# A change to a kernel

A Trainium2 kernel in Tile for eight cores. Each change is traced through the code before it is run; then its result is given, and at the end why.

## The inputs

From the reference program:

~~~python
kernel_name = 'mk_conv_preact_d2_conv_nhwc32_4b165c'
def setup_float32(seed: int = 0):
    np.random.seed(seed)
    _w = jnp.asarray
    def _rec_inputs():
        import jax
        import jax.numpy as jnp
        _gk = jax.random.key(0)
        x = -0.0002928 + 1 * jax.random.normal(jax.random.fold_in(_gk, 1), (16, 256, 32, 32), jnp.float32)
        return x
    x = _rec_inputs()
    def _L0_conv_setup():
        import jax, jax.numpy as jnp
        import numpy as np
        B, C, W, H = (16, 256, 32, 32)
        HEADS = 4
        key = jax.random.key(0)
        ks = jax.random.split(key, 9)
        d = C // HEADS
        return {'x': jax.random.normal(ks[0], (B, C, W, H), jnp.float32), 'Wq': jax.random.normal(ks[1], (C, C), jnp.float32) * 0.05, 'bq': jax.random.normal(ks[2], (C,), jnp.float32) * 0.05, 'Wk': jax.random.normal(ks[3], (C, C), jnp.float32) * 0.05, 'bk': jax.random.normal(ks[4], (C,), jnp.float32) * 0.05, 'Wv': jax.random.normal(ks[5], (C, C), jnp.float32) * 0.05, 'bv': jax.random.normal(ks[6], (C,), jnp.float32) * 0.05, 'rel_h': jax.random.normal(ks[7], (1, HEADS, d, 1, H), jnp.float32), 'rel_w': jax.random.normal(ks[8], (1, HEADS, d, W, 1), jnp.float32)}
    _L0_conv_all = _L0_conv_setup()
    _L0_conv_in = {k: v for k, v in _L0_conv_all.items() if k in ('Wq', 'bq', 'Wk', 'bk', 'Wv', 'bv', 'rel_h', 'rel_w', )}
    del _L0_conv_all
    def _L1_conv_setup():
        import jax, jax.numpy as jnp
        import numpy as np
        B, C, W, H = (16, 256, 32, 32)
        HEADS = 4
        key = jax.random.key(0)
        ks = jax.random.split(key, 9)
        d = C // HEADS
        return {'x': jax.random.normal(ks[0], (B, C, W, H), jnp.float32), 'Wq': jax.random.normal(ks[1], (C, C), jnp.float32) * 0.05, 'bq': jax.random.normal(ks[2], (C,), jnp.float32) * 0.05, 'Wk': jax.random.normal(ks[3], (C, C), jnp.float32) * 0.05, 'bk': jax.random.normal(ks[4], (C,), jnp.float32) * 0.05, 'Wv': jax.random.normal(ks[5], (C, C), jnp.float32) * 0.05, 'bv': jax.random.normal(ks[6], (C,), jnp.float32) * 0.05, 'rel_h': jax.random.normal(ks[7], (1, HEADS, d, 1, H), jnp.float32), 'rel_w': jax.random.normal(ks[8], (1, HEADS, d, W, 1), jnp.float32)}
    _L1_conv_all = _L1_conv_setup()
    _L1_conv_in = {k: v for k, v in _L1_conv_all.items() if k in ('Wq', 'bq', 'Wk', 'bk', 'Wv', 'bv', 'rel_h', 'rel_w', )}
    del _L1_conv_all
    return {
        "x": x,
        "L0_conv_Wq": _L0_conv_in["Wq"],
        "L0_conv_bq": _L0_conv_in["bq"],
        "L0_conv_Wk": _L0_conv_in["Wk"],
        "L0_conv_bk": _L0_conv_in["bk"],
        "L0_conv_Wv": _L0_conv_in["Wv"],
        "L0_conv_bv": _L0_conv_in["bv"],
        "L0_conv_rel_h": _L0_conv_in["rel_h"],
        "L0_conv_rel_w": _L0_conv_in["rel_w"],
        "L1_conv_Wq": _L1_conv_in["Wq"],
        "L1_conv_bq": _L1_conv_in["bq"],
        "L1_conv_Wk": _L1_conv_in["Wk"],
        "L1_conv_bk": _L1_conv_in["bk"],
        "L1_conv_Wv": _L1_conv_in["Wv"],
        "L1_conv_bv": _L1_conv_in["bv"],
        "L1_conv_rel_h": _L1_conv_in["rel_h"],
        "L1_conv_rel_w": _L1_conv_in["rel_w"],
    }
def setup_inputs():
    return {k: jnp.asarray(v).astype(jnp.bfloat16) for k, v in setup_float32(0).items()}
~~~

## The kernel

This version passes the check below. Parts that the changes do not touch are left out, as marked.

~~~python
import concourse.bass as bass
import concourse.tile as tile
from concourse import mybir
from concourse.libnrt import PhysicalAddress, get_dma_mask_from_physical, logical_to_physical_core_id
BF = mybir.dt.bfloat16
F32 = mybir.dt.float32
I32 = mybir.dt.int32
ALU = mybir.AluOpType
AF = mybir.ActivationFunctionType
AX = mybir.AxisListType
ET = mybir.EngineType
NB = 2
HEADS, D = 4, 64
N = 1024
CT = 2
GROUPS = 16
PARTS = ((0, 512), (512, 256), (768, 256))
N_ARMS = 256
EPS = 1e-5
RECIP_LO, RECIP_HI = 1e-34, 1e25
WV_NORM = 100.0
CHECKS = 16 * 8 + 4
LNAMES = ("L0_conv_", "L1_conv_")
def input_shard_spec():
    return {"x": (("core_a", "core_b", "hbm"), None, None, None)}
class Net:
    def __init__(self, tc, ins, outs, fast, tag):
        self.tc, self.nc, self.ins, self.outs = tc, tc.nc, ins, outs
        self.fast, self.tag = fast, tag
        self.xh, self.vt, self.x1, self.zt, self.pt, self.ot, self.av = {}, {}, {}, {}, {}, {}, {}
        self.outt, self.ab, self.sq, self.gtmp = {}, {}, {}, {}
    def pools(self, stack):
        tc, t = self.tc, self.tag
        e = stack.enter_context
        self.const = e(tc.tile_pool(name=t + "const", bufs=1))
        self.work = e(tc.tile_pool(name=t + "work", bufs=2))
        PS = bass.MemoryType.PSUM
        self.ps_s = e(tc.tile_pool(name=t + "pss", bufs=2, space=PS))
        self.ps_av = e(tc.tile_pool(name=t + "psav", bufs=2, space=PS))
        self.ps_m = e(tc.tile_pool(name=t + "psm", bufs=2, space=PS))
    def load(self):
        nc, ins, cp = self.nc, self.ins, self.const
        self.x = [cp.tile([128, CT, N], BF, name=f"x{b}") for b in range(NB)]
        xin = ins["x"].rearrange("b (k p) w h -> b p k (w h)", p=128)
        nc.sync.dma_start(out=self.x[0][:, 0, :], in_=xin[0, :, 0, :])
        nc.scalar.dma_start(out=self.x[0][:, 1, 0:512], in_=xin[0, :, 1, 0:512])
        nc.sync.dma_start(out=self.x[0][:, 1, 512:N], in_=xin[0, :, 1, 512:N])
        nc.scalar.preload_act_table_set("natural_log_exp_and_others")
        self.wn = {(l, w): cp.tile([128, CT, 256], BF, name=f"wn{l}{w}") for l in range(2) for w in "qkv"}
        self.bqk16 = cp.tile([128, 2, HEADS], BF, name="bqk16")
        self.bv16 = cp.tile([128, 2, CT], BF, name="bv16")
        self.b0 = cp.tile([96, 2, D], BF, name="b0")
        self.rh = cp.tile([64, 2, HEADS, 32], BF, name="rh")
        self.rw = cp.tile([64, 2, HEADS, 32], BF, name="rw")
        def weight(l, w, q):
            q.dma_start(out=self.wn[l, w][:], in_=ins[LNAMES[l] + "W" + w].rearrange("(k p) c -> p k c", p=128))
        def rels(l, q):
            q.dma_start(out=self.rh[:, l], in_=ins[LNAMES[l] + "rel_h"].rearrange("a e d b h -> d (a e) (b h)"))
            q.dma_start(out=self.rw[:, l], in_=ins[LNAMES[l] + "rel_w"].rearrange("a e d w b -> d (a e) (w b)"))
        def biases(l, q):
            L = LNAMES[l]
            with nc.allow_non_contiguous_dma(reason="bias columns"):
                q.dma_start(out=self.bqk16[0:64, l], in_=ins[L + "bq"].rearrange("(e d) -> d e", d=D))
                q.dma_start(out=self.bqk16[64:128, l], in_=ins[L + "bk"].rearrange("(e d) -> d e", d=D))
                q.dma_start(out=self.bv16[:, l], in_=ins[L + "bv"].rearrange("(k p) -> p k", p=128))
        weight(0, "q", nc.sync)
        weight(0, "k", nc.sync)
        rels(0, nc.sync)
        for i, w in enumerate("qk"):
            nc.sync.dma_start(out=self.b0[64:96, i], in_=ins[LNAMES[0] + "b" + w][0:D].unsqueeze(0).to_broadcast([32, D]))
        weight(0, "v", nc.sync)
        nc.sync.dma_start(out=self.x[1][:], in_=xin[1])
        for l in range(2):
            biases(l, nc.sync)
        rels(1, nc.sync)
        for w in "qkv":
            weight(1, w, nc.sync)
        self.busy = cp.tile([128, 512], BF, name="busy")
        self.ident = cp.tile([128, 128], BF, name="ident")
        self.ones = cp.tile([128, 128], F32, name="ones")
        self.ones16 = cp.tile([128, 128], BF, name="ones16")
        self.eps = cp.tile([128, 1], F32, name="eps")
        self.zero = cp.tile([128, GROUPS], F32, name="zero")
        self.half = cp.tile([128, GROUPS], F32, name="half")
        nc.gpsimd.memset(self.half[:], -0.5)
        nc.vector.memset(self.busy[:], 0.0)
        nc.vector.memset(self.ident[:], 0.0)
        nc.gpsimd.affine_select(out=self.ident[:], in_=self.ident[:], compare_op=ALU.not_equal, fill=1.0,
                                base=0, pattern=[[-1, 128]], channel_multiplier=1)
        nc.vector.memset(self.ones16[:], 1.0)
        nc.vector.memset(self.ones[:], 1.0)
        nc.vector.memset(self.eps[:], EPS)
        nc.vector.memset(self.zero[:], 0.0)
        self.bqk = [cp.tile([128, HEADS], F32, name=f"bqk{l}") for l in range(2)]
        self.bv = [cp.tile([128, CT], F32, name=f"bv{l}") for l in range(2)]
        self.R = cp.tile([128, CHECKS], F32, name="recips")
        self.wz = [cp.tile([128, CT, HEADS, 128], BF, name=f"wz{l}") for l in range(2)]
        self.wv = [cp.tile([128, CT, 256], BF, name=f"wv{l}") for l in range(2)]
        self.y = [[cp.tile([128, 32, 32], BF, name=f"y{l}{h}") for h in range(HEADS)] for l in range(2)]
        self.st = {}
    def bias_casts(self, l):
        nc = self.nc
        nc.gpsimd.tensor_copy(self.bqk[l][:], self.bqk16[:, l])
        nc.gpsimd.tensor_copy(self.bv[l][:], self.bv16[:, l])
    def first_head(self):
        nc, cp, wk, x = self.nc, self.const, self.work, self.x[0]
        self.onehot = cp.tile([96, 32], BF, name="onehot")
        oneg = cp.tile([128, GROUPS], F32, name="oneg")
        gmean = cp.tile([128, 4, GROUPS, 2], F32, name="gmean")
        eye32 = cp.tile([32, 32], F32, name="eye32")
        with nc.allow_low_precision("one-hot"):
            nc.vector.tensor_reduce(self.onehot[:], self.ident[0:96].rearrange("p (a h) -> p h a", a=4), axis=AX.X,
                                    op=ALU.add)
        nc.vector.tensor_reduce(oneg[:], self.ident[:].rearrange("p (a g t) -> p g a t", a=4, t=2), axis=AX.XY,
                                op=ALU.add)
        nc.vector.tensor_scalar(gmean[:], oneg[:].unsqueeze(1).unsqueeze(3).to_broadcast([128, 4, GROUPS, 2]),
                                1.0 / (2 * 32 * 256), None, op0=ALU.mult)
        nc.vector.tensor_copy(eye32[:], self.ident[0:32, 0:32])
        sums = self.ps_av.tile([128, 2, 32], F32, name="tsums", tag="av")
        s = wk.tile([128, 2], F32, name="tsum", tag="tsum")
        def add_up(i, src, k, cs=range(8)):
            for c in cs:
                nc.tensor.matmul(sums[:, i], src[:, c * 128:(c + 1) * 128], self.ones16[:, 0:32],
                                 start=i == 0 and k == 0 and c == 0, stop=k == CT - 1 and c == 7,
                                 skip_group_check=True)
        sq = [wk.tile([128, N], BF, name=f"sqb{k}", tag=f"sqb{k}", bufs=1) for k in range(CT)]
        for c in (slice(0, 512), slice(512, 768)):
            nc.scalar.activation(sq[0][:, c], x[:, 0, c], AF.Square)
        for k, c in ((0, slice(768, N)), (1, slice(0, 512)), (1, slice(512, N))):
            nc.vector.tensor_tensor(sq[k][:, c], x[:, k, c], x[:, k, c], op=ALU.mult)
        early = self.ps_av.tile([128, 512], F32, name="early", tag="av")
        def warm(ps, *widths):
            for n in widths:
                nc.tensor.matmul(ps[:, 0:n], self.busy[:, 0:128], self.busy[:, 0:n], start=True, stop=True)
        warm(early, 512, 512, 512, 512, 256)
        add_up(0, x[:, 0], 0)
        warm(early, 512)
        add_up(0, x[:, 1], 1, range(4))
        add_up(1, sq[0], 0, (6, 7, 0, 1, 2, 3))
# ... lines 140 to 143 left out
        nc.vector.tensor_copy(s[:], sums[:, :, 0])
        self.wtrans(0, "q", "s", (0,))
        self.wtrans(0, "k", "v", (0,))
        cps = self.ps_av.tile([128, 2], F32, name="cps", tag="av")
        nc.tensor.matmul(cps[:], gmean[:].rearrange("p a g t -> p (a g t)"), s[:], start=True, stop=True)
        wsp = self.ps_av.tile([64, 128], F32, name="wsp", tag="av")
        for k in range(CT):
            nc.tensor.matmul(wsp[:], self.ones16[:, 0:64], self.wz[0][:, k, 0, :], start=k == 0, stop=k == CT - 1)
        zps = []
        for hf in range(2):
            c = slice(hf * 512, hf * 512 + 512)
            zps.append(self.ps_s.tile([128, 512], F32, name=f"zps0{hf}", tag="s"))
            for k in range(CT):
                nc.tensor.matmul(zps[hf][:], self.wz[0][:, k, 0, :], x[:, k, c], start=k == 0, stop=False)
        evacs = self.wtrans(0, "q", "s", (1,), True) + self.wtrans(0, "k", "s", (1,), True)
        co = wk.tile([128, 8], F32, name="co", tag="co")
        nc.scalar.activation(co[:, 1:2], cps[:, 0:1], AF.Square)
        nc.vector.scalar_tensor_tensor(co[:, 2:3], cps[:, 1:2], co[:, 1:2], self.zero[:, 0:1], op0=ALU.subtract,
                                       op1=ALU.max)
        mean = wk.tile([128, 1], F32, name="mean", tag="mean")
        nc.vector.tensor_copy(mean[:], cps[:, 0:1])
        wsb = wk.tile([64, 128], F32, name="wsb", tag="wsb")
        fold = wk.tile([96, 128], BF, name="fold", tag="fold")
        nc.vector.tensor_scalar(wsb[:], wsp[:], mean[0:64], -1.0, op0=ALU.mult, op1=ALU.mult)
        nc.vector.tensor_copy(fold[0:64], wsb[:])
        nc.vector.tensor_tensor(fold[32:64], wsb[32:64], fold[32:64], op=ALU.subtract)
        nc.scalar.activation(co[:, 3:4], co[:, 2:3], AF.Ln, bias=self.eps[:])
        nc.scalar.activation(co[:, 5:6], co[:, 3:4], AF.Exp, scale=-0.5)
        nc.scalar.activation(co[:, 4:5], co[:, 3:4], AF.Exp, scale=0.5)
        diag = wk.tile([32, 2, 32], F32, name="diag", tag="diag")
        nc.scalar.activation(diag[:, 0], eye32[:], AF.Copy, scale=co[0:32, 5:6])
        nc.scalar.activation(fold[64:96], self.b0[64:96].rearrange("p a d -> p (a d)"), AF.Copy, scale=co[64:96, 4:5])
        nc.vector.scalar_tensor_tensor(co[:, 6:7], mean[:], -1.0, co[:, 5:6], op0=ALU.mult, op1=ALU.mult)
        ab = [cp.tile([128, 32], F32, name=f"ab0{i}") for i in range(2)]
        rps = [self.ps_av.tile([128, 32], F32, name=f"rps{i}", tag="av") for i in range(2)]
        nc.tensor.matmul(rps[0][:], self.ones[0:32], diag[:, 0], start=True, stop=True)
        nc.scalar.copy(ab[0][:], rps[0][:])
        nc.scalar.activation(diag[:, 1], eye32[:], AF.Copy, scale=co[0:32, 6:7])
        for f in evacs:
            f()
        self.zt[0] = wk.tile([128, N], BF, name="z", tag="z", bufs=3)
        z = self.zt[0]
        yf = self.y[0][0][64:128].rearrange("p w h -> p (w h)")
        v3 = "p (w h) -> p w h"
        for hf in range(2):
            nc.tensor.matmul(zps[hf][:], fold[:], self.onehot[:].unsqueeze(1).to_broadcast([96, 16, 32]), start=False,
                             stop=True)
        nc.tensor.matmul(rps[1][:], self.ones[0:32], diag[:, 1], start=True, stop=True)
        late = self.ps_av.tile([128, 512], F32, name="late", tag="av")
        warm(late, 512, 512)
        vevacs = self.wtrans(0, "v", "s", (0, 1), True)
        for hf in range(2):
            c = slice(hf * 512, hf * 512 + 512)
            nc.vector.tensor_tensor(z[:, c].rearrange(v3, h=32), zps[hf][:].rearrange(v3, h=32),
                                    ab[0][:].unsqueeze(1).to_broadcast([128, 16, 32]), op=ALU.mult)
            if hf == 0:
                nc.scalar.copy(ab[1][:], rps[1][:])
            (nc.scalar.copy if hf == 0 else nc.vector.tensor_copy)(yf[:, c], z[0:64, c])
        for f in vevacs:
            f()
        self.ab[0] = [ab[i][:].unsqueeze(1) for i in range(2)]
    def rel(self, l, h):
        shp = [64, 32, 32]
        self.nc.gpsimd.tensor_tensor(
            self.y[l][h][0:64], self.rh[:, l, h, :].unsqueeze(1).to_broadcast(shp),
            self.rw[:, l, h, :].unsqueeze(2).to_broadcast(shp), op=ALU.add)
    def wtrans(self, l, w, eng, kos=(0, 1), later=False):
        nc = self.nc
        evacs = []
        cp = nc.vector.tensor_copy if eng == "v" else nc.scalar.copy
        for ko in kos:
            ps = self.ps_m.tile([128, CT, 128], BF, name="wps", tag="m")
            for kc in range(CT):
                nc.tensor.transpose(ps[:, kc, :], self.wn[l, w][:, ko, kc * 128:(kc + 1) * 128], self.ident[:])
            if w == "v":
                dst, src = self.wv[l][:, :, ko * 128:(ko + 1) * 128], ps[:]
            else:
                o = 0 if w == "q" else 64
                dst, src = self.wz[l][:, :, 2 * ko:2 * ko + 2, o:o + 64], ps[:].rearrange("c k (e d) -> c k e d", d=D)
            evacs.append(lambda dst=dst, src=src: cp(dst, src))
            if not later:
                evacs.pop()()
        return evacs
    def gn_src(self, b, l):
        return self.x[b] if l == 0 else self.x1[b]
    def gn_square(self, b, l, k):
        x = self.gn_src(b, l)[:, k, :]
        sq = self.sq[b, k] = self.work.tile([128, N], F32, name="sq", tag="sq")
        self.nc.gpsimd.tensor_tensor(sq[:], x, x, op=ALU.mult)
    def gn_sums(self, b, l, k):
        nc, wk = self.nc, self.work
        x = self.gn_src(b, l)[:, k, :]
        if k == 0:
            self.st[b] = wk.tile([128, CT, 2, GROUPS], F32, name="st", tag="st")
        nc.vector.tensor_reduce(self.st[b][:, k, 0], x.rearrange("p (w g t) -> p g w t", g=GROUPS, t=2), axis=AX.XY,
                                op=ALU.add)
    def gn_squares(self, b, k):
        self.nc.vector.tensor_reduce(self.st[b][:, k, 1],
                                     self.sq[b, k][:].rearrange("p (w g t) -> p g w t", g=GROUPS, t=2), axis=AX.XY,
                                     op=ALU.add)
    def gn_both(self, b):
        pool, st = self.nc.gpsimd, self.st[b]
        both = self.work.tile([128, 2, GROUPS], F32, name="gboth", tag="gboth")
        self.both = [self.work.tile([128, 2, GROUPS], BF, name=f"gpair{i}", tag=f"gpair{i}") for i in range(2)]
        pool.tensor_tensor(both[:], st[:, 0], st[:, 1], op=ALU.add)
        pool.tensor_copy(self.both[0][:], both[:])
        pool.tensor_tensor(self.both[1][:], both[:], self.both[0][:], op=ALU.subtract)
    def gn_coef(self, b):
        nc, wk, st = self.nc, self.work, self.st[b]
        both = self.both
        ps = self.ps_m.tile([128, 2, GROUPS], F32, name="gnps", tag="m")
        for i in range(2):
            nc.tensor.matmul(ps[:], self.ones16[:], both[i][:], start=i == 0, stop=i == 1)
        m = wk.tile([128, 2, GROUPS], F32, name="gm", tag="gm")
        v = wk.tile([128, GROUPS], F32, name="gv", tag="gv")
        ab = wk.tile([128, 2, GROUPS], F32, name="gab", tag="gab")
        nc.vector.tensor_scalar(m[:], ps[:], 1.0 / (2 * 32 * 256), None, op0=ALU.mult)
        nc.vector.tensor_tensor(v[:], m[:, 0], m[:, 0], op=ALU.mult)
        nc.vector.tensor_tensor(v[:], m[:, 1], v[:], op=ALU.subtract)
        nc.vector.tensor_scalar(v[:], v[:], 0.0, EPS, op0=ALU.max, op1=ALU.add)
        self.gn = m, v, ab
    def gn_coef2(self, b):
        nc = self.nc
        m, v, ab = self.gn
        nc.gpsimd.tensor_tensor(ab[:, 0], v[:], self.half[:], op=ALU.pow)
        nc.gpsimd.tensor_tensor(ab[:, 1], m[:, 0], ab[:, 0], op=ALU.mult)
        nc.gpsimd.tensor_tensor(ab[:, 1], self.zero[:], ab[:, 1], op=ALU.subtract)
        self.ab[b] = [ab[:, i].unsqueeze(1).unsqueeze(3) for i in range(2)]
    def gn_apply(self, b, l, hf, parts=((0, 0), (0, 1), (1, 0), (1, 1)), sub=slice(0, 512)):
        nc, wk = self.nc, self.work
        x = self.gn_src(b, l)
        if hf == 0 and parts[0] == (0, 0) and sub.start == 0:
            self.xh[b] = wk.tile([128, CT, N], BF, name="xh", tag="xh", bufs=2)
        xh = self.xh[b]
        a, o = self.ab[b]
        if len(a.shape) == 4:
            view, shp = (lambda t: t.rearrange("p (w g t) -> p w g t", g=GROUPS, t=2)), [128, (sub.stop - sub.start) // 32, GROUPS, 2]
        else:
            view, shp = (lambda t: t.rearrange("p (w h) -> p w h", h=32)), [128, (sub.stop - sub.start) // 32, 32]
        c = slice(hf * 512 + sub.start, hf * 512 + sub.stop)
        for k, add in parts:
            e1 = nc.gpsimd if k else nc.vector
            if add:
                e1.tensor_tensor(view(xh[:, k, c]), view(self.gtmp[k][:, sub]), o.to_broadcast(shp), op=ALU.add)
            else:
                self.gtmp[k] = wk.tile([128, 512], F32, name="gtmp", tag=f"gtmp{k}", bufs=2)
                e1.tensor_tensor(view(self.gtmp[k][:, sub]), view(x[:, k, c]), a.to_broadcast(shp), op=ALU.mult)
    def projz(self, t, width=512):
        nc = self.nc
        b, l, h = self.unit(t)
        tiles = {}
        def step(half, c, k):
            if c == 0 and k == 0:
                if half == 0:
                    self.zt[t] = self.work.tile([128, N], BF, name="z", tag="z", bufs=3)
                tiles[half] = self.ps_m.tile([128, 512], F32, name="zps", tag="m")
            z, ps = self.zt[t], tiles[half]
            nc.tensor.matmul(ps[:, c:c + width], self.wz[l][:, k, h, :],
                             self.xh[b][:, k, half * 512 + c:half * 512 + c + width], start=k == 0, stop=k == CT - 1)
            if c + width == 512 and k == CT - 1:
                cols = slice(half * 512, half * 512 + 512)
                nc.vector.tensor_scalar(z[:, cols], ps[:], self.bqk[l][:, h:h + 1], None, op0=ALU.add)
                yf = self.y[l][h][64:128].rearrange("p w h -> p (w h)")
                nc.vector.tensor_copy(yf[:, cols], z[0:64, cols])
        return [lambda a=(half, c, k): step(*a) for half in range(2) for c in range(0, 512, width) for k in range(CT)]
    def projv(self, b, l):
        nc = self.nc
        tiles = {}
        def step(j):
            jp, i = j // 2, j % 2
            if j == 0:
                v = self.work.tile([128, 8, HEADS, D + 1], BF, name="vt", tag="vt", bufs=2)
                nc.gpsimd.memset(v[:, :, :, D:D + 1], 1.0)
                self.vt[b] = v
            if i == 0:
                tiles[jp] = self.ps_m.tile([128, 2, HEADS, D], F32, name="vps", tag="m")
            ps = tiles[jp]
            for k in range(CT):
                nc.tensor.matmul(ps[:, i].rearrange("p e d -> p (e d)"), self.xh[b][:, k, j * 128:(j + 1) * 128],
                                 self.wv[l][:, k, :], start=k == 0, stop=k == CT - 1)
            if i == 1:
                nc.vector.tensor_copy(self.vt[b][:, 2 * jp:2 * jp + 2, :, 0:D], ps[:])
        return [lambda j=j: step(j) for j in range(8)]
    def unit(self, t):
        b, l = ((0, 0), (1, 0), (0, 1), (1, 1))[t // 4]
        return b, l, t % 4
    def score(self, t, j):
        nc = self.nc
        b, l, h = self.unit(t)
        if j == 0:
            self.pt[t] = self.work.tile([128, 8, N], BF, name="pt", tag="pt", bufs=3)
        ps = self.ps_s.tile([128, N], F32, name="sps", tag="s")
        yf = self.y[l][h][:].rearrange("p w h -> p (w h)")
        for i in range(2):
            c = slice(i * 512, i * 512 + 512)
            nc.tensor.matmul(ps[:, c], self.zt[t][:, j * 128:(j + 1) * 128], yf[:, c], start=True, stop=True)
        nc.scalar.activation(self.pt[t][:, j], ps[:], AF.Exp)
    def score_last(self, t, s):
        nc = self.nc
        b, l, h = self.unit(t)
        if s == 0:
            self.pt[t] = self.work.tile([128, 8, N], BF, name="pt", tag="pt", bufs=3)
# ... lines 346 to 349 left out
        ps = self.ps_s.tile([128, blocks, w], F32, name="sps", tag="s")
        q = self.y[l][h][:].rearrange("p w h -> p (w h)")[:, c0:c0 + w]
        for i in range(blocks):
            nc.tensor.matmul(ps[:, i], self.zt[t][:, (j0 + i) * 128:(j0 + i + 1) * 128], q, start=True, stop=True)
        step = blocks // 2 if s == 7 else blocks
        for i in range(0, blocks, step):
            nc.scalar.activation(self.pt[t][:, j0 + i:j0 + i + step, c0:c0 + w], ps[:, i:i + step], AF.Exp)
    def score_safe(self, t, m):
        nc, wk = self.nc, self.work
        b, l, h = self.unit(t)
        if m == 0:
            self.pt[t] = wk.tile([128, 8, N], BF, name="pt", tag="pt", bufs=3)
        ps = self.ps_s.tile([128, N], F32, name="sps", tag="s")
        yf = self.y[l][h][:].rearrange("p w h -> p (w h)")
        for i in range(2):
            nc.tensor.matmul(ps[:, i * 512:(i + 1) * 512], yf[:, m * 128:(m + 1) * 128],
                             self.zt[t][:, i * 512:(i + 1) * 512], start=True, stop=True)
        mx = wk.tile([128, 1], F32, name="mx", tag="mx")
        nc.vector.tensor_reduce(mx[:], ps[:], axis=AX.X, op=ALU.max)
        nc.vector.tensor_scalar(mx[:], mx[:], -1.0, None, op0=ALU.mult)
        pr = wk.tile([128, N], BF, name="pr", tag="pr")
        nc.scalar.activation(pr[:], ps[:], AF.Exp, bias=mx[:])
        for q in range(2):
            tp = self.ps_m.tile([128, 4, 128], BF, name="ptp", tag="m")
# ... lines 374 to 377 left out
    def attnv(self, t, m, js=range(8)):
        nc = self.nc
        b, l, h = self.unit(t)
        if m % 4 == 0 and js[0] == 0:
            self.av[t] = self.ps_av.tile([128, 4, D + 1], F32, name="av", tag="av")
        av = self.av[t]
        for j in js:
            nc.tensor.matmul(av[:, m % 4, :], self.pt[t][:, j, m * 128:(m + 1) * 128], self.vt[b][:, j, h, :],
                             start=j == 0, stop=j == 7)
        if m % 4 == 3 and js[-1] == 7:
            self.normalize(t, m - 3, 4, av)
    def attnv_last(self, t, part, js):
# ... lines 390 to 393 left out
        if js[0] == 0:
            self.av[t, part] = self.ps_av.tile([128, n, D + 1], F32, name="av", tag="av")
        av = self.av[t, part]
# ... lines 397 to 403 left out
    def normalize(self, t, m0, n, av):
        nc = self.nc
        if t % 2 == 0 and m0 == 0:
            self.ot[t // 2] = self.work.tile([128, 8, 128], BF, name="o", tag="o", bufs=3)
        o = self.ot[t // 2]
        r = self.R[:, t * 8 + m0:t * 8 + m0 + n]
        nc.vector.reciprocal(r, av[:, :, D])
        c0 = (t % 2) * D
        nc.vector.tensor_tensor(o[:, m0:m0 + n, c0:c0 + D], av[:, :, 0:D], r.unsqueeze(2).to_broadcast([128, n, D]),
                                op=ALU.mult)
    def finish(self, t, half, rows=slice(0, 128), cols=None, split=False):
# ... lines 415 to 419 left out
        tiles = []
        def step(q):
            if q == 0:
                tiles.append(self.ps_m.tile([128, width], BF, name="fps", tag="m"))
            ps = tiles[0]
            for i in range(q * width // 256, (q + 1) * width // 256):
                nc.tensor.transpose(ps[0:rows.stop, i * 128:(i + 1) * 128],
                                    self.ot[t // 2][:, cols.start // 128 + i, 0:rows.stop], self.ident[:])
            if q == 1 and not split:
                evac()
        def evac():
            ps = tiles[0]
            if l == 0:
                if k == 0 and half == 0:
                    self.x1[b] = self.work.tile([128, CT, N], F32, name="x1", tag="x1", bufs=2)
                base, o = self.x[b], self.x1[b][:, k, cols]
            else:
                if half == 0 and rows.start == 0:
                    self.outt[b, k] = self.work.tile([128, N], BF, name="outt", tag="outt", bufs=4)
                base, o = self.x1[b], self.outt[b, k][rows, cols]
            nc.vector.scalar_tensor_tensor(o, ps[rows], self.bv[l][rows, k:k + 1], base[rows, k, cols], op0=ALU.add,
                                           op1=ALU.add)
        return [lambda q=q: step(q) for q in range(2)] + ([evac] if split else [])
    def value_norms(self):
        nc = self.nc
        for l in range(2):
            r = self.R[:, 128 + 2 * l:130 + 2 * l]
            nc.vector.tensor_reduce(r, self.wn[l, "v"][:], axis=AX.X, op=ALU.add, apply_absolute_value=True)
            nc.vector.tensor_scalar(r, r, RECIP_HI / WV_NORM, 1.0, op0=ALU.mult, op1=ALU.add)
    def count_good(self, i, lo, hi):
        nc, wk = self.nc, self.work
        eng = nc.gpsimd if i else nc.vector
        if i == 0:
            self.good = wk.tile([128, 1], BF, name="good", tag="good")
        g = wk.tile([128, hi - lo], BF, name="inwin", tag=f"inwin{i}")
        eng.tensor_scalar(g[:], self.R[:, lo:hi], RECIP_LO, None, op0=ALU.is_ge)
        if i:
            h = wk.tile([128, hi - lo], BF, name="below", tag="below")
            eng.tensor_scalar(h[:], self.R[:, lo:hi], RECIP_HI, None, op0=ALU.is_le)
            self.good2 = [g, h]
        else:
            eng.scalar_tensor_tensor(g[:], self.R[:, lo:hi], RECIP_HI, g[:], op0=ALU.is_le, op1=ALU.mult)
            with nc.allow_low_precision("counts up to 120"):
                eng.tensor_reduce(self.good[:], g[:], axis=AX.X, op=ALU.add)
FULL = slice(0, 128)
def schedule(net, ship, flag, done):
    fill = {}
    def at(t, j, f):
        fill.setdefault((t, j), []).append(f)
    halves = iter([(t, m, js) for t in range(13) for m in range(8) for js in (range(4), range(4, 8))])
    fewer = {(1, 2), (1, 3), (5, 4), (5, 5), (9, 2), (9, 3), (9, 4), (9, 5)}
    more = {(1, 5), (2, 6), (7, 0), (7, 1), (10, 6), (10, 7), (11, 0), (11, 1)}
    for g in range(10, 114):
        s = divmod(g, 8)
        for _ in range(2 - (s in fewer) + (s in more)):
            at(*s, lambda a=next(halves): net.attnv(*a))
    for m, j in enumerate((2, 3, 3, 4, 4, 5, 5, 6)):
        at(14, j, lambda m=m: net.attnv(13, m))
    for m, j in enumerate((1, 1, 1, 1, 2, 2, 3, 3)):
        at(15, j, lambda m=m: net.attnv(14, m))
    at(15, 2, lambda: send_half(0))
    at(15, 5, lambda: send_half(1))
    at(15, 7, lambda: send_last(0))
    for part, j0, slot in ((0, 0, 4), (0, 4, 5), (1, 0, 7), (1, 4, 7), (2, 0, 8)):
        at(15, slot, lambda part=part, j0=j0: net.attnv_last(15, part, range(j0, j0 + 4)))
    for k in range(CT):
        at(0, 2 + 3 * k, lambda k=k: net.gn_square(1, 0, k))
        at(1, 3 * k, lambda k=k: net.gn_sums(1, 0, k))
        at(1, 2 + 3 * k, lambda k=k: net.gn_squares(1, k))
    at(1, 7, lambda: net.gn_both(1))
    at(2, 1, lambda: net.gn_coef(1))
    at(2, 1, lambda: net.gn_coef2(1))
    for hf in range(2):
        at(2, 6 + hf, lambda hf=hf: net.gn_apply(1, 0, hf))
    for h in range(HEADS):
        at(3, 2 * h, lambda h=h: net.rel(1, h))
    for h in range(2, HEADS):
        at(0, 2 * h, lambda h=h: net.rel(0, h))
    at(0, 2, lambda: net.gn_apply(0, 0, 1, ((0, 0), (0, 1))))
    for i, w in enumerate("qkv"):
        for ko in range(2):
            at(*((0, 7), (1, 0), (1, 4), (2, 7), (6, 6), (6, 7))[2 * i + ko], lambda w=w, ko=ko: net.wtrans(1, w, "v", (ko,)))
    def spread(t, slots, steps):
        for j, f in zip(slots, steps):
            at(t + j // 8, j % 8, f)
    for t in range(16):
        b, l, h = net.unit(t)
        if h == 0:
            spread(t, (1, 1, 2, 2, 5, 5, 6, 6) if t == 0 else (0, 0, 2, 2, 4, 4, 6, 6), net.projv(b, l))
        if t + 1 < 16:
            if t == 0:
                spread(t, (3, 3, 4, 4), net.projz(t + 1))
            elif h == 0:
                spread(t, (1, 3, 5, 5), net.projz(t + 1))
            elif h == 2:
                spread(t - 1, range(7, 15) if t == 14 else range(6, 14), net.projz(t + 1, 256))
            elif h == 3:
                spread(t, (3, 4, 5, 6) if t > 3 else (1, 4, 5, 6), net.projz(t + 1))
            else:
                spread(t, (0, 1, 4, 5) if t in (5, 9) else (0, 1, 2, 3), net.projz(t + 1))
        if t % 2 == 1 and t < 12:
            k = h // 2
            steps = net.finish(t, 0) + net.finish(t, 1)
            if l == 0 and h == 3:
                spread(t + 2, (2, 2, 3, 3), steps)
                done_at = 3
            else:
                done_at = 6 if t == 11 else 7
                spread(t + 2, (3, 4, 5, 6) if t == 11 else (2, 3, 7, 7), steps)
            if l == 1:
                at(t + 2, done_at, lambda b=b, k=k: ship(net, b, k, FULL, slice(0, N)))
            else:
                spread(t + 2, (done_at + 1, done_at + 1, done_at + (4 if h == 3 else 8)),
                       [lambda b=b, k=k: net.gn_square(b, 1, k), lambda b=b, k=k: net.gn_sums(b, 1, k),
                        lambda b=b, k=k: net.gn_squares(b, k)])
                if h == 3:
                    at(t + 3, 1, lambda b=b: net.gn_both(b))
                    at(t + 3, 3, lambda b=b: net.gn_coef(b))
                    at(t + 3, 3, lambda b=b: net.gn_coef2(b))
                    for hf in range(2):
                        at(t + 3 + hf, (7 if t == 7 else 6) if hf == 0 else 1, lambda b=b, hf=hf: net.gn_apply(b, 1, hf))
    def send_head(t, hf):
        rows = slice(64 * (t % 2), 64 * (t % 2) + 64)
        for f in net.finish(t, hf, rows):
            f()
        if hf == 1:
            ship(net, 1, 0, rows, slice(0, N))
    def send_half(hf):
        for f in net.finish(14, hf, slice(0, 64)):
            f()
        ship(net, 1, 1, slice(0, 64), slice(512 * hf, 512 * hf + 512))
    def last_part(part):
        c0, w = PARTS[part]
        return slice(64, 128), slice(c0, c0 + w)
    def send_last(part):
        for f in net.finish(15, 0, *last_part(part)):
            f()
        ship(net, 1, 1, *last_part(part))
    for t, slots in ((12, (1, 3)), (13, (7, 8))):
        for hf in range(2):
            at(14 + slots[hf] // 8, slots[hf] % 8, lambda t=t, hf=hf: send_head(t, hf))
    at(13, 0, net.value_norms)
    at(15, 4, lambda: net.count_good(0, 0, 120))
    net.load()
    with net.tc.manual_schedule(engines={ET.PE, ET.Activation, ET.DVE, ET.Pool, ET.SP}):
        net.rel(0, 0)
        net.first_head()
        for c in (0, 256):
            net.gn_apply(0, 0, 0, ((0, 0), (0, 1)), slice(c, c + 256))
        net.gn_apply(0, 0, 0, ((1, 0), (1, 1)))
        net.bias_casts(0)
        net.gn_apply(0, 0, 1, ((1, 0), (1, 1)))
        net.bias_casts(1)
        net.rel(0, 1)
        for t in range(16):
            for j in range(9):
                if j < 8:
                    (net.score_last if t == 15 else net.score)(t, j)
                for f in fill.get((t, j), []):
                    f()
        *turn, evac = net.finish(15, 0, *last_part(1), split=True)
        net.attnv_last(15, 2, (4, 5))
        net.attnv_last(15, 2, (6, 7))
# ... lines 583 to 592 left out
def schedule_safe(net, ship):
    net.load()
    for l in range(2):
        net.bias_casts(l)
        for w in "qkv":
            net.wtrans(l, w, "v")
        for h in range(HEADS):
            net.rel(l, h)
    for t in range(16):
# ... lines 602 to 625 left out
SHIPS = 9
def kernel_body(tc, ins, outs):
# ... lines 628 to 630 left out
    dram = nc.dram_tensor("recv", [2, 8, 128, N], BF)
    groups = [list(range(8))]
    outv = out.rearrange("(r b) (k p) w h -> r b k p (w h)", b=NB, p=128)
    def arms(engines):
        for arm in tc.SwitchCoreId(engines, n=N_ARMS):
            rank = arm.logical % 8
            node = arm.node_id_4 & 1
            dst = logical_to_physical_core_id(arm.logical - rank, node, trn_type="TRN2")
            yield arm, rank, dst
    def fast(passed):
        with ExitStack() as stack:
            keep = stack.enter_context(tc.tile_pool(name="keep", bufs=1))
            late = [keep.tile([128, 8, N // 4 if i > 1 else N], BF, name=f"late{i}") for i in range(4)]
            counts = keep.tile([1, CHECKS - 119], F32, name="counts")
            flag = keep.tile([1, 1], F32, name="flag")
            flags = keep.tile([1, 8, 1], F32, name="flags")
# ... lines 647 to 656 left out
                def land(r):
                    return dram[i, r] if i < 2 else late[i - 5][rows, r] if i > 6 else late[k][rows, r, cols]
# ... lines 659 to 679 left out
            def send_flag(net):
                n = CHECKS - 120
                ps = net.ps_av.tile([1, 1 + n], F32, name="cnt", tag="av")
                nc.tensor.matmul(ps[:, 0:1], net.ones16[:, 0:1], net.good[:], start=True, stop=True)
                for i in range(2):
                    nc.tensor.matmul(ps[:, 1:1 + n], net.ones16[:, 0:1], net.good2[i][:], start=i == 0, stop=i == 1)
                nc.scalar.activation(counts[:], ps[:], AF.Copy, accum_out=flag[:])
                nc.scalar.dma_start(out=outv[0, 1, 1, 64:128, 512:N], in_=net.outt[1, 1][64:128, 512:N])
                cc.remote_dma_broadcast_einops(flags[:], flag[:], remote_sem=cc.sems[9], repeat="R p f -> S p R f",
                                                local_sem=cc.sems[10])
            def done(net):
                cc.wait_inc(cc.sems[9], 16, acquire=[flags[:]])
                with nc.allow_low_precision("counts"):
                    nc.vector.tensor_reduce(passed[:], flags[:], axis=AX.XY, op=ALU.add)
                flag_inc = nc.gpsimd.remote_dma_broadcast_local_sem_inc
                for arm, rank, dst in arms([ET.Pool]):
                    mine = SHIPS * get_dma_mask_from_physical(arm.pa.phys, dst).bit_count() if rank else 0
                    cc.wait_inc(cc.sems[10], mine + flag_inc, block_collective=True,
                                acquire_for_writing=[flag[:]] + [net.outt[b, k][:] for b in range(NB) for k in range(CT)])
            schedule(net, ship, send_flag, done)
    def safe():
        with ExitStack() as stack:
            keep = stack.enter_context(tc.tile_pool(name="skeep", bufs=1))
            every = [keep.tile([128, 8, N], BF, name=f"every{i}") for i in range(2)]
# ... lines 704 to 706 left out
            def ship(net, b, k):
                buf = every[count[0] % 2]
                count[0] += 1
                with tc.collective(replica_groups=groups, shared_outs=[buf[:]], sems=1) as cc:
                    cc.remote_dma_broadcast_einops(buf[:], net.outt[b, k][:], remote_sem=cc.sems[0],
                                                   repeat="R p f -> S p R f")
                    cc.wait_inc(cc.sems[0], 16, acquire=[buf[:]])
                nc.sync.dma_start(out=outv[:, b, k].rearrange("r p n -> p r n"), in_=buf[:])
            schedule_safe(net, ship)
    with tc.tile_pool(name="verdict", bufs=1) as vp:
        passed = vp.tile([1, 1], I32, name="passed")
# ... lines 718 to 721 left out
def kernel(tc, ins, outs):
    kernel_body(tc, ins, outs)
~~~

## The check

Each version is built for the chip and then run in the instruction-level simulator with its race detector on. The run must end, and the outputs must be finite and agree with the reference within bounds. A version can fail by a data race, a semaphore race, a deadlock, NaN or inf, wrong values, a read of memory that it has not written, or a refusal by the build. The simulator fills memory that was never written with NaN and refuses most reads of bytes that still belong to an earlier tile. Tile gives a tile its slot at its first write; tiles of one tag take their slots in the order in which the code first writes them, while other ready work may be reordered; a deadlock over slots is found when the kernel is built.

## Change 1, to the kernel above

~~~diff
--- before.py
+++ after.py
@@ -63,12 +63,12 @@
                 q.dma_start(out=self.bqk16[0:64, l], in_=ins[L + "bq"].rearrange("(e d) -> d e", d=D))
                 q.dma_start(out=self.bqk16[64:128, l], in_=ins[L + "bk"].rearrange("(e d) -> d e", d=D))
                 q.dma_start(out=self.bv16[:, l], in_=ins[L + "bv"].rearrange("(k p) -> p k", p=128))
+        weight(0, "v", nc.scalar)
         weight(0, "q", nc.sync)
         weight(0, "k", nc.sync)
         rels(0, nc.sync)
         for i, w in enumerate("qk"):
             nc.sync.dma_start(out=self.b0[64:96, i], in_=ins[LNAMES[0] + "b" + w][0:D].unsqueeze(0).to_broadcast([32, D]))
-        weight(0, "v", nc.sync)
         nc.sync.dma_start(out=self.x[1][:], in_=xin[1])
         for l in range(2):
             biases(l, nc.sync)
@@ -116,6 +116,8 @@
         nc.vector.tensor_scalar(gmean[:], oneg[:].unsqueeze(1).unsqueeze(3).to_broadcast([128, 4, GROUPS, 2]),
                                 1.0 / (2 * 32 * 256), None, op0=ALU.mult)
         nc.vector.tensor_copy(eye32[:], self.ident[0:32, 0:32])
+        hot = cp.tile([64, 4, 32], BF, name="hot")
+        nc.vector.tensor_copy(hot[:], self.onehot[0:64].unsqueeze(1).to_broadcast([64, 4, 32]))
         sums = self.ps_av.tile([128, 2, 32], F32, name="tsums", tag="av")
         s = wk.tile([128, 2], F32, name="tsum", tag="tsum")
         def add_up(i, src, k, cs=range(8)):
@@ -146,25 +148,37 @@
         self.wtrans(0, "k", "v", (0,))
         cps = self.ps_av.tile([128, 2], F32, name="cps", tag="av")
         nc.tensor.matmul(cps[:], gmean[:].rearrange("p a g t -> p (a g t)"), s[:], start=True, stop=True)
+        (vevac,) = self.wtrans(0, "v", "s", (0,), True)
         wsp = self.ps_av.tile([64, 128], F32, name="wsp", tag="av")
         for k in range(CT):
             nc.tensor.matmul(wsp[:], self.ones16[:, 0:64], self.wz[0][:, k, 0, :], start=k == 0, stop=k == CT - 1)
-        zps = []
+        ztile = [self.ps_s.tile([128, 2, 512], F32, name=f"zps0{hf}", tag="s") for hf in range(2)]
+        zps = [ztile[hf][:, 0] for hf in range(2)]
+        rps = [ztile[1][:, 1, 0:32], ztile[1][:, 1, 32:64]]
+        wvp = ztile[0][0:64, 1, 0:128]
         for hf in range(2):
             c = slice(hf * 512, hf * 512 + 512)
-            zps.append(self.ps_s.tile([128, 512], F32, name=f"zps0{hf}", tag="s"))
             for k in range(CT):
-                nc.tensor.matmul(zps[hf][:], self.wz[0][:, k, 0, :], x[:, k, c], start=k == 0, stop=False)
-        evacs = self.wtrans(0, "q", "s", (1,), True) + self.wtrans(0, "k", "s", (1,), True)
+                nc.tensor.matmul(zps[hf], self.wz[0][:, k, 0, :], x[:, k, c], start=k == 0, stop=False)
+        for k in range(CT):
+            nc.tensor.matmul(wvp, self.ones16[:, 0:64], self.wv[0][:, k, 0:128], start=k == 0, stop=k == CT - 1)
+        vps = [self.ps_av.tile([128, 4, 128], F32, name=f"vps0{q}", tag="av") for q in range(2)]
+        def raw_v(*js):
+            for j in js:
+                for k in range(CT):
+                    nc.tensor.matmul(vps[j // 4][:, j % 4], x[:, k, j * 128:(j + 1) * 128], self.wv[0][:, k, 0:128],
+                                     start=j % 4 == 0 and k == 0, stop=False, skip_group_check=True)
+        raw_v(0, 1, 2, 3)
         co = wk.tile([128, 8], F32, name="co", tag="co")
         nc.scalar.activation(co[:, 1:2], cps[:, 0:1], AF.Square)
         nc.vector.scalar_tensor_tensor(co[:, 2:3], cps[:, 1:2], co[:, 1:2], self.zero[:, 0:1], op0=ALU.subtract,
                                        op1=ALU.max)
-        mean = wk.tile([128, 1], F32, name="mean", tag="mean")
-        nc.vector.tensor_copy(mean[:], cps[:, 0:1])
+        vevac()
+        nmean = wk.tile([128, 1], F32, name="nmean", tag="nmean")
+        nc.vector.tensor_scalar(nmean[:], cps[:, 0:1], -1.0, None, op0=ALU.mult)
         wsb = wk.tile([64, 128], F32, name="wsb", tag="wsb")
         fold = wk.tile([96, 128], BF, name="fold", tag="fold")
-        nc.vector.tensor_scalar(wsb[:], wsp[:], mean[0:64], -1.0, op0=ALU.mult, op1=ALU.mult)
+        nc.vector.tensor_scalar(wsb[:], wsp[:], nmean[0:64], None, op0=ALU.mult)
         nc.vector.tensor_copy(fold[0:64], wsb[:])
         nc.vector.tensor_tensor(fold[32:64], wsb[32:64], fold[32:64], op=ALU.subtract)
         nc.scalar.activation(co[:, 3:4], co[:, 2:3], AF.Ln, bias=self.eps[:])
@@ -173,34 +187,40 @@
         diag = wk.tile([32, 2, 32], F32, name="diag", tag="diag")
         nc.scalar.activation(diag[:, 0], eye32[:], AF.Copy, scale=co[0:32, 5:6])
         nc.scalar.activation(fold[64:96], self.b0[64:96].rearrange("p a d -> p (a d)"), AF.Copy, scale=co[64:96, 4:5])
-        nc.vector.scalar_tensor_tensor(co[:, 6:7], mean[:], -1.0, co[:, 5:6], op0=ALU.mult, op1=ALU.mult)
+        foldv = wk.tile([64, 128], BF, name="foldv", tag="foldv")
+        nc.scalar.activation(foldv[:], wvp, AF.Copy, scale=nmean[0:64])
+        nc.vector.tensor_tensor(co[:, 6:7], nmean[:], co[:, 5:6], op=ALU.mult)
+        nc.vector.scalar_tensor_tensor(foldv[32:64], wvp[32:64], nmean[32:64], foldv[32:64], op0=ALU.mult,
+                                       op1=ALU.subtract)
         ab = [cp.tile([128, 32], F32, name=f"ab0{i}") for i in range(2)]
-        rps = [self.ps_av.tile([128, 32], F32, name=f"rps{i}", tag="av") for i in range(2)]
-        nc.tensor.matmul(rps[0][:], self.ones[0:32], diag[:, 0], start=True, stop=True)
-        nc.scalar.copy(ab[0][:], rps[0][:])
+        nc.tensor.matmul(rps[0], self.ones[0:32], diag[:, 0], start=True, stop=True)
+        nc.scalar.copy(ab[0][:], rps[0])
         nc.scalar.activation(diag[:, 1], eye32[:], AF.Copy, scale=co[0:32, 6:7])
-        for f in evacs:
-            f()
         self.zt[0] = wk.tile([128, N], BF, name="z", tag="z", bufs=3)
         z = self.zt[0]
         yf = self.y[0][0][64:128].rearrange("p w h -> p (w h)")
         v3 = "p (w h) -> p w h"
         for hf in range(2):
-            nc.tensor.matmul(zps[hf][:], fold[:], self.onehot[:].unsqueeze(1).to_broadcast([96, 16, 32]), start=False,
+            nc.tensor.matmul(zps[hf], fold[:], self.onehot[:].unsqueeze(1).to_broadcast([96, 16, 32]), start=False,
                              stop=True)
-        nc.tensor.matmul(rps[1][:], self.ones[0:32], diag[:, 1], start=True, stop=True)
-        late = self.ps_av.tile([128, 512], F32, name="late", tag="av")
-        warm(late, 512, 512)
-        vevacs = self.wtrans(0, "v", "s", (0, 1), True)
+        nc.tensor.matmul(rps[1], self.ones[0:32], diag[:, 1], start=True, stop=True)
+        raw_v(4, 5, 6, 7)
+        for q in range(2):
+            nc.tensor.matmul(vps[q][:], hot[:].rearrange("p a h -> p (a h)"), foldv[:].unsqueeze(1).to_broadcast([64, 4, 128]), start=False, stop=True,
+                             skip_group_check=True)
+        evacs = self.wtrans(0, "q", "s", (1,), True) + self.wtrans(0, "k", "s", (1,), True)
         for hf in range(2):
             c = slice(hf * 512, hf * 512 + 512)
-            nc.vector.tensor_tensor(z[:, c].rearrange(v3, h=32), zps[hf][:].rearrange(v3, h=32),
+            nc.vector.tensor_tensor(z[:, c].rearrange(v3, h=32), zps[hf].rearrange(v3, h=32),
                                     ab[0][:].unsqueeze(1).to_broadcast([128, 16, 32]), op=ALU.mult)
             if hf == 0:
-                nc.scalar.copy(ab[1][:], rps[1][:])
+                nc.scalar.copy(ab[1][:], rps[1])
             (nc.scalar.copy if hf == 0 else nc.vector.tensor_copy)(yf[:, c], z[0:64, c])
-        for f in vevacs:
+        for f in evacs:
             f()
+        self.first_v = [lambda q=q: nc.vector.tensor_scalar(
+            self.vt[0][:, 4 * q:4 * q + 4, 0:2, 0:D], vps[q][:].rearrange("p j (e d) -> p j e d", d=D), co[:, 5:6], None,
+            op0=ALU.mult) for q in range(2)]
         self.ab[0] = [ab[i][:].unsqueeze(1) for i in range(2)]
     def rel(self, l, h):
         shp = [64, 32, 32]
@@ -306,15 +326,16 @@
                 yf = self.y[l][h][64:128].rearrange("p w h -> p (w h)")
                 nc.vector.tensor_copy(yf[:, cols], z[0:64, cols])
         return [lambda a=(half, c, k): step(*a) for half in range(2) for c in range(0, 512, width) for k in range(CT)]
+    def value_tile(self, b):
+        v = self.vt[b] = self.work.tile([128, 8, HEADS, D + 1], BF, name="vt", tag="vt", bufs=2)
+        self.nc.gpsimd.memset(v[:, :, :, D:D + 1], 1.0)
     def projv(self, b, l):
         nc = self.nc
         tiles = {}
         def step(j):
             jp, i = j // 2, j % 2
             if j == 0:
-                v = self.work.tile([128, 8, HEADS, D + 1], BF, name="vt", tag="vt", bufs=2)
-                nc.gpsimd.memset(v[:, :, :, D:D + 1], 1.0)
-                self.vt[b] = v
+                self.value_tile(b)
             if i == 0:
                 tiles[jp] = self.ps_m.tile([128, 2, HEADS, D], F32, name="vps", tag="m")
             ps = tiles[jp]
@@ -323,6 +344,20 @@
                                  self.wv[l][:, k, :], start=k == 0, stop=k == CT - 1)
             if i == 1:
                 nc.vector.tensor_copy(self.vt[b][:, 2 * jp:2 * jp + 2, :, 0:D], ps[:])
+        return [lambda j=j: step(j) for j in range(8)]
+    def projv_pair(self, b, l, e0):
+        nc = self.nc
+        tiles = {}
+        def step(j):
+            q, i = j // 4, j % 4
+            if i == 0:
+                tiles[q] = self.ps_m.tile([128, 4, 2, D], F32, name="vps", tag="m")
+            ps = tiles[q]
+            for k in range(CT):
+                nc.tensor.matmul(ps[:, i].rearrange("p e d -> p (e d)"), self.xh[b][:, k, j * 128:(j + 1) * 128],
+                                 self.wv[l][:, k, e0 * D:e0 * D + 128], start=k == 0, stop=k == CT - 1)
+            if i == 3:
+                nc.vector.tensor_copy(self.vt[b][:, 4 * q:4 * q + 4, e0:e0 + 2, 0:D], ps[:])
         return [lambda j=j: step(j) for j in range(8)]
     def unit(self, t):
         b, l = ((0, 0), (1, 0), (0, 1), (1, 1))[t // 4]
@@ -489,8 +524,6 @@
     at(1, 7, lambda: net.gn_both(1))
     at(2, 1, lambda: net.gn_coef(1))
     at(2, 1, lambda: net.gn_coef2(1))
-    for hf in range(2):
-        at(2, 6 + hf, lambda hf=hf: net.gn_apply(1, 0, hf))
     for h in range(HEADS):
         at(3, 2 * h, lambda h=h: net.rel(1, h))
     for h in range(2, HEADS):
@@ -499,13 +532,20 @@
     for i, w in enumerate("qkv"):
         for ko in range(2):
             at(*((0, 7), (1, 0), (1, 4), (2, 7), (6, 6), (6, 7))[2 * i + ko], lambda w=w, ko=ko: net.wtrans(1, w, "v", (ko,)))
+    for hf in range(2):
+        at(2, 6 + hf, lambda hf=hf: net.gn_apply(1, 0, hf))
     def spread(t, slots, steps):
         for j, f in zip(slots, steps):
             at(t + j // 8, j % 8, f)
     for t in range(16):
         b, l, h = net.unit(t)
         if h == 0:
-            spread(t, (1, 1, 2, 2, 5, 5, 6, 6) if t == 0 else (0, 0, 2, 2, 4, 4, 6, 6), net.projv(b, l))
+            if t == 0:
+                at(0, 1, lambda: net.wtrans(0, "v", "v", (1,)))
+                spread(0, (2, 3), [lambda q=q: net.first_v[q]() for q in range(2)])
+                spread(t, (5, 5, 5, 5, 6, 6, 6, 6), net.projv_pair(b, l, 2))
+            else:
+                spread(t, (0, 0, 2, 2, 4, 4, 6, 6), net.projv(b, l))
         if t + 1 < 16:
             if t == 0:
                 spread(t, (3, 3, 4, 4), net.projz(t + 1))
@@ -562,6 +602,7 @@
     at(15, 4, lambda: net.count_good(0, 0, 120))
     net.load()
     with net.tc.manual_schedule(engines={ET.PE, ET.Activation, ET.DVE, ET.Pool, ET.SP}):
+        net.value_tile(0)
         net.rel(0, 0)
         net.first_head()
         for c in (0, 256):
~~~

### Trace

1. The hunks, in order.
 - `load`: `weight(0, "v", ...)` moves from the sync queue to the scalar queue and is issued earlier. It fills `wn[0,"v"]`.
 - `first_head`, start: new const tile `hot` [64,4,32] BF, copied from `onehot[0:64]`.
 - `first_head`, middle: `wtrans(0,"v","s",(0,),True)` is called early and its evacuation is kept as `vevac`. `zps`, `rps` and `wvp` become views of two `ztile` [128,2,512] F32 tiles, tag "s". `wvp` matmuls, `vps` tiles (tag "av", two) and `raw_v(0, 1, 2, 3)` are added. `vevac()` follows later. `mean` becomes `nmean`.
 - `first_head`, end: `foldv` is new, and so are `raw_v(4, 5, 6, 7)` and the fold matmuls into `vps`. `late` and its warm matmuls go. The q/k evacuations move down, and `first_v` is stored.
 - `projv`: its vt allocation moves into `value_tile`. `projv_pair` is new, tag "m".
 - `schedule`: `gn_apply(1, 0, hf)` is registered later. t = 0 uses `wtrans(0,"v","v",(1,))`, `first_v` and `projv_pair`. `value_tile(0)` is called first.

2. Load move. `wn[0,"v"]` is written by one DMA on the scalar queue. Its first reader is the transpose in `wtrans(0,"v",...)`, a tracked dependency, and the early position only makes the data arrive sooner. The destination and the rearrangement are the same. Closed by `q.dma_start(out=self.wn[l, w][:], ...)`.

3. `hot`. `onehot` has 96 rows, and row p is one-hot at p % 32. It is written by the `tensor_reduce` above the copy. `hot` takes rows 0 to 63 and is SBUF to SBUF at start partition 0. As lhsT, `hot` is [64, 128]: K = 64, M = 128, with column a*32+h selecting row h and row 32+h. The operand shapes fit.

4. PSUM space. Tag "s" already held [128, N] F32, which is 4 KiB or two banks, in `score`; `ztile` has 2*512*4 = 4096 bytes as well. `vps` is 4*128*4 = 2048 bytes, one bank. `projv_pair`'s tile is 4*2*64*4 = 2048 bytes. The total remains 4 + 2 + 2 = 8 banks.

5. Banks inside `ztile`. `zps[hf]` is index 0, the first bank; `wvp` and `rps` are index 1, the second. Could the `start=True` of `wvp` or `rps` clear the open `zps` group? The Trainium skill's PSUM page says that a first matmul clears bits of its own 2 KiB bank only, so the `zps` groups survive. `rps[1]`'s start clears bits in `rps[0]`'s bank but not its data, and `rps[0]` is complete by then. No loss.

6. `vps` groups. In `raw_v`, `start=j % 4 == 0 and k == 0` appears once per bank: j = 0 for `vps[0]`, j = 4 for `vps[1]`. For j = 1, k = 0 the bits of columns 128 to 255 are clear, so it overwrites; k = 1 adds. The fold matmul with `start=False` then adds over all 512 columns. The accumulation is sound.

7. "av" slots, two of them: sums, early, cps, wsp, `vps00`, `vps01`. `vps00` needs cps's slot. cps's readers are the ACT Square, the DVE `scalar_tensor_tensor` and the DVE `nmean`. Could PE wait for ever there? Before the Square, ACT holds nothing that waits on `raw_v`, and DVE's two readers come before `wsb` and depend only on the Square. `vps01` needs wsp, released by the `wsb` operation, which needs only `nmean`. No cycle arises from these slots.

8. Who writes `wv[0]` before its first read? `load` only declares it: `self.wv = [cp.tile([128, CT, 256], BF, name=f"wv{l}") for l in range(2)]`. The only printed writer is the "v" branch of `wtrans`, through `evacs.append(lambda dst=dst, src=src: cp(dst, src))`. It runs at once only under `if not later: evacs.pop()()`. The new call passes `True` for `later`, so nothing writes at that line; the transposes land in the "m" tile and the copy waits in `vevac`.

9. The order of code after that call is: wsp matmuls, `zps` matmuls, then `nc.tensor.matmul(wvp, self.ones16[:, 0:64], self.wv[0][:, k, 0:128], ...)` for k = 0, 1. Next comes `raw_v(0, 1, 2, 3)` with rhs `self.wv[0][:, k, 0:128]`, eight matmuls. Then `co`, Square and `scalar_tensor_tensor`; only then `vevac()`. So ten matmuls read columns 0 to 127 of `wv[0]` before the instruction that writes them.

10. Can dependency tracking turn this around? Dependencies follow the order in which instructions are traced: the matmul traced first is a reader with no earlier writer, and `vevac` traced later becomes a write after read, which waits for those matmuls. Thus the tracker holds the copy behind the reads instead of before them. `manual_schedule` covers PE and ACT and offers nothing to swap the two.

11. Could an unseen line supply the bytes? Lines 140 to 143 of `first_head` are left out. They stand between the squares' `add_up` and the `s` copy, and nothing printed hints at a `wv` write there. The old code evacuated the v transposes only through `vevacs`, at the end of `first_head`, with no reader of `wv[0]` in between. The new `wtrans(0,"v","s",(0,),True)` itself transposes the block that `vevac` stores, which marks it as the intended writer.

12. Remaining places. `foldv` rows 0 to 63 are bf16(wvp * nmean). Rows 32 to 63 are replaced by wvp * nmean minus that, with one PSUM tensor input, all starting at partition 32. The algebra gives high and low parts. `first_v` multiplies by `co[:, 5:6]`; partition p of block j is position j*128+p with h = p % 32, which matches the per-partition statistics.

13. `vt[0]`: `value_tile(0)` runs before `first_head`, and the deferred `first_v` lambdas look up `self.vt[0]` at slots (0,2) and (0,3). `attnv` starts at slot (1,2), after heads 0 and 1 are stored. `vps` is released at (0,3), ahead of the first `av` tile.

14. `projv_pair(b, l, 2)` reads columns 128 to 255 of `wv[0]`, written by `wtrans(0,"v","v",(1,))` at (0,1) and read at (0,5). It also reads `xh[0]`, whose last parts come at (0,2). Its tile starts per 128-column block with k = 0, and every block finishes before the next begins. `gn_apply(1,0,hf)` at (2,7) now follows `wtrans(1,"k",...)`; the two touch different tiles.

15. Weighing. Slots, banks, shapes and accumulation flags hold. The one fault is certain on every schedule: the `wvp` and first `raw_v` matmuls consume `wv[0]` columns that no earlier instruction wrote. The simulator's never-written memory is NaN, and the read itself is a violation, met before any NaN reaches an output. A lesser possibility is that the builder trips over a read of a tile with no slot yet, since the slot comes at the first write. The forecast is a failure by a read of unwritten memory.

Verdict before the run: it reads memory that it has not written, or goes out of bounds (chance of passing: 4 in 100).

### Result

The version read memory that it had not written, or went out of bounds.

~~~text
concourse.bass_interp.WorkerFailure: Worker process crashed during simulation: 1 (exit code 1), 2 (exit code 1), 3 (exit code 1), 4 (exit code 1), 5 (exit code 1), 6 (exit code 1), 7 (exit code 1), 8 (exit code 1)
Worker 1 raised RuntimeError: Attempt to read data for sbuf tensor wv0_186 (id: 41) accessed memory that's uninitialized
(The other workers' errors are in this exception's `raised`, and on stderr.)
~~~

## Trying a fix

Steps 8 to 10 found this fault. The message's `wv0_186` is `wv[0]`, and its uninitialized read is that of the `wvp` matmuls, the first readers. The repair must issue `vevac()` before them; that also precedes `raw_v(0, 1, 2, 3)`, so one move covers both.

~~~diff
--- before.py
+++ after.py
@@ -161,4 +161,5 @@
             for k in range(CT):
                 nc.tensor.matmul(zps[hf], self.wz[0][:, k, 0, :], x[:, k, c], start=k == 0, stop=False)
+        vevac()
         for k in range(CT):
             nc.tensor.matmul(wvp, self.ones16[:, 0:64], self.wv[0][:, k, 0:128], start=k == 0, stop=k == CT - 1)
@@ -174,5 +175,4 @@
         nc.vector.scalar_tensor_tensor(co[:, 2:3], cps[:, 1:2], co[:, 1:2], self.zero[:, 0:1], op0=ALU.subtract,
                                        op1=ALU.max)
-        vevac()
         nmean = wk.tile([128, 1], F32, name="nmean", tag="nmean")
         nc.vector.tensor_scalar(nmean[:], cps[:, 0:1], -1.0, None, op0=ALU.mult)
~~~

The copy is now traced before every read of `wv[0]` columns 0 to 127, so the matmuls wait for it. On the ScalarE queue it stands before the Square and needs only transposes that TensorE has already been given, so no cycle forms. Slots and space totals stay as they were. What remains is a second fault in the split value path that the early stop hid, in its accumulation flags or its numbers; the trace of both looks sound. Chance of passing: 88 in 100.

The patched version passed the check.

The run confirms that the moved `vevac()` supplies `wv[0]` in time and that no second fault was hidden behind the first in the simulator; the patched version was not run on a chip. The patch cures the fault. It keeps every part of the change and gives up only an ordering: the copy now stands ahead of the Square on ScalarE, which queues behind it.

## Why change 1 failed

The deciding rule comes from the order of the code: a dependency runs from an earlier traced write to a later read, so a deferred copy produces nothing for readers traced before its closure is called. Before the change, `vevacs` ran at the end of `first_head`, ahead of `projv`, the first reader of `wv[0]`. A chip would be harmed too: the ten matmuls would take whatever SBUF held, and `foldv` and `vps` carry that into the values of heads 0 and 1 (not run).

The trace in hindsight. The forecast before the run was right, and by the true cause. Steps 8 and 9 decided it, and the count of 2 + 8 = 10 earlier matmuls recounts correctly.

Step 2's "only makes the data arrive sooner" is an unproven timing claim that decides nothing. Step 10, on tracking by traced order, is borne out by the message and by the pass after the move.

Step 11 argued from left-out lines of `first_head`; the result settles that nothing there wrote these bytes first. Step 15's lesser possibility, that the builder trips, is settled: the failure came during simulation.

The pass of the patched version supports steps 4 to 6 and 12 to 14 in the simulator only. It also supports step 7, since the first `raw_v` still stands ahead of the readers of cps and wsp there, and the build found no deadlock over slots.

To carry over. When a helper is called with a flag that defers its evacuation, find the line that runs the returned closure and check that every new reader of the destination is issued after it.
